# A change to a kernel

A Trainium2 kernel in Tile for eight cores. Each change is traced through the code before it is run; then its result is given, and at the end why.

## The inputs

From the reference program:

~~~python
kernel_name = 'mk_adaln_d2_jaxref_r8_c28d15'
~~~

The reference program's inputs, by name, type and shape, before any split over the cores:

~~~text
L0_attn_x: bfloat16 [16, 256, 128]
L0_attn_Wg: bfloat16 [1, 128]
L0_attn_bg: bfloat16 [1]
L0_attn_Wout: bfloat16 [128, 128]
L0_attn_bout: bfloat16 [128]
L0_ffn_m1: bfloat16 [128, 64]
L0_ffn_m2: bfloat16 [64, 8, 64]
L0_ffn_mb: bfloat16 [8, 64]
L0_ffn_w1: bfloat16 [128, 8, 64]
L0_ffn_w2: bfloat16 [64, 8, 128]
L0_ffn_b2: bfloat16 [128]
L0_c: bfloat16 [16, 128]
L0_wmod: bfloat16 [128, 768]
L1_attn_wq: bfloat16 [1024, 128]
L1_attn_wk: bfloat16 [1024, 128]
L1_attn_wv: bfloat16 [1024, 128]
L1_attn_wo: bfloat16 [128, 1024]
L1_ffn_U1: bfloat16 [128, 32]
L1_ffn_V1: bfloat16 [32, 512]
L1_ffn_b1: bfloat16 [512]
L1_ffn_U2: bfloat16 [512, 32]
L1_ffn_V2: bfloat16 [32, 128]
L1_ffn_b2: bfloat16 [128]
L1_c: bfloat16 [16, 128]
L1_wmod: bfloat16 [128, 768]
~~~

## The kernel

This version passes the check below.

~~~python
import ml_dtypes
import numpy as np
import concourse.bass as bass
import concourse.tile as tile
from concourse import mybir
BF = mybir.dt.bfloat16
F32 = mybir.dt.float32
I32 = mybir.dt.int32
ALU = mybir.AluOpType
AF = mybir.ActivationFunctionType
AX = mybir.AxisListType
NEG = -1.0e30
def input_shard_spec():
    s = ("core_a", "core_b", "hbm")
    return {
        "L0_attn_x": (s, None, None),
        "L0_c": (s, None),
        "L1_c": (s, None),
    }
def _consts():
    r = np.arange(128)
    eye = np.eye(128)
    imod = eye.copy()
    imod[0, :] = 1.0
    row0 = np.zeros((128, 128))
    row0[0, :] = 1.0
    n = r % 64
    o = (n % 8) * 8 + n // 8
    swp = (n // 8) * 8 + (n % 8 + 4) % 8
    src = np.where(r < 64, n, swp)
    dup = (src[:, None] == src[None, :]).astype(np.float64)
    inv = 1.0 / 10000.0 ** (np.arange(0, 64, 2) / 64.0)
    ang = np.arange(256)[None, :] * inv[:, None]
    cos = np.cos(ang)[o % 32]
    sin = np.sin(ang)[o % 32] * np.where(o < 32, 1.0, -1.0)[:, None]
    rope = np.where(r[:, None] < 64, cos, sin)
    tk = np.where(r[:, None] > r[None, :], NEG, 0.0)
    tq = np.where(r[None, :] > r[:, None], NEG, 0.0)
    cst = np.concatenate([eye, imod, row0, dup, rope, tk, tq], axis=1)
    return cst.astype(np.float32).astype(ml_dtypes.bfloat16)
def kernel(tc: tile.TileContext, ins: dict, outs: list) -> None:
    nc = tc.nc
    out = outs[0]
    cst_d = nc.inline_tensor(_consts(), name="cst")
    with (
        tc.sbuf_pool(name="con", bufs=1) as con,
        tc.sbuf_pool(name="wk", bufs=2) as wk,
        tc.psum_pool(name="pa", bufs=2) as pa,
        tc.psum_pool(name="pb", bufs=2) as pb,
        tc.tile_pool(name="dr", bufs=2, space=bass.MemoryType.DRAM) as dr,
    ):
        def mma(dt=F32, n=512):
            return pa.tile([128, n], dt, name="mma", tag="a")
        def mmb(dt=F32, n=512):
            return pb.tile([128, n], dt, name="mmb", tag="b")
        mmx = (mma, mmb)
        stp = {}
        s0_guard = tc.psum_pool(name="ps0", bufs=4)
        stp["s0"] = s0_guard.__enter__()
        def s0(dt=F32, n=512):
            return stp["s0"].tile([128, n], dt, name="s0", tag="s0")
        def st(dt=F32, n=1024):
            return stp["st"].tile([128, n], dt, name="st", tag="st")
        warm = con.tile([128, 1], F32, name="warm")
        nc.vector.memset(warm[:], 0.0)
        x_nat = con.tile([128, 2, 2, 128], BF, name="x_nat")
        cst = con.tile([128, 1024], BF, name="cst_sb")
        wmod = con.tile([128, 2, 768], BF, name="wmod")
        cols = con.tile([128, 5], BF, name="cols")
        cT = con.tile([128, 2, 2], BF, name="cT")
        def xload(b):
            nc.sync.dma_start(
                out=x_nat[:, b, :, :].rearrange("p i d -> p (i d)"),
                in_=ins["L0_attn_x"][b, :, :].rearrange("(p i) d -> p (i d)", i=2),
            )
        xload(0)
        nc.scalar.dma_start(out=cT[:, 0, :], in_=ins["L0_c"][:, :].rearrange("b k -> k b"))
        nc.scalar.dma_start(out=cT[:, 1, :], in_=ins["L1_c"][:, :].rearrange("b k -> k b"))
        xload(1)
        nc.scalar.activation(warm[:], warm[:], AF.Tanh)
        nc.sync.dma_start(out=wmod[:, 0, :], in_=ins["L0_wmod"][:, :])
        nc.sync.dma_start(out=cst[:, 0:128], in_=cst_d[:, 0:128])
        nc.gpsimd.dma_start(out=cols[:, 0:1], in_=ins["L0_attn_Wg"][:, :].rearrange("o d -> d o"))
        nc.gpsimd.dma_start(out=cols[:, 1:2], in_=ins["L0_attn_bg"][:].partition_broadcast(128))
        wout = con.tile([128, 128], BF, name="wout")
        nc.sync.dma_start(out=wout[:], in_=ins["L0_attn_Wout"][:, :])
        m1 = con.tile([128, 64], BF, name="m1")
        nc.sync.dma_start(out=m1[:], in_=ins["L0_ffn_m1"][:, :])
        m2 = con.tile([64, 512], BF, name="m2")
        nc.sync.dma_start(out=m2[:], in_=ins["L0_ffn_m2"][:, :, :].rearrange("l x y -> l (x y)"))
        w1 = con.tile([128, 512], BF, name="w1")
        nc.sync.dma_start(out=w1[:], in_=ins["L0_ffn_w1"][:, :, :].rearrange("l x y -> l (x y)"))
        w2n = con.tile([128, 4, 128], BF, name="w2n")
        for jj in range(2):
            nc.sync.dma_start(out=w2n[jj * 64 : (jj + 1) * 64, :, :], in_=ins["L0_ffn_w2"][:, jj::2, :])
        nc.sync.dma_start(out=wmod[:, 1, :], in_=ins["L1_wmod"][:, :])
        nc.sync.dma_start(out=cst[:, 128:1024], in_=cst_d[:, 128:1024])
        wn = con.tile([128, 3, 8, 128], BF, name="wn")
        for i, k in enumerate(("L1_attn_wq", "L1_attn_wk", "L1_attn_wv")):
            nc.sync.dma_start(out=wn[:, i, :, :], in_=ins[k][:, :].rearrange("(p j) d -> p j d", j=8))
        won = con.tile([128, 1024], BF, name="won")
        nc.sync.dma_start(out=won[:], in_=ins["L1_attn_wo"][:, :])
        ident = cst[:, 0:128]
        imod = cst[:, 128:256]
        row0 = cst[:, 256:384]
        dup = cst[:, 384:512]
        rope = cst[:, 512:768]
        tk = cst[:, 768:896]
        tq = cst[:, 896:1024]
        ident32 = con.tile([128, 128], F32, name="ident32")
        ones = con.tile([128, 128], BF, name="ones")
        mhalf = con.tile([128, 2], F32, name="mhalf")
        nc.vector.memset(mhalf[:], -0.5)
        nc.vector.memset(ones[:], 1.0)
        wrm = con.tile([128, 512], BF, name="wrm")
        nc.vector.memset(wrm[:], 0.0)
        for _ in range(5):
            pwm = s0()
            for _ in range(2):
                nc.tensor.matmul(pwm[:], lhsT=ones[:], rhs=wrm[:], start=True, stop=True)
        vt = {}
        for b in range(2):
            vt[b] = con.tile([128, 2, 16, 65], BF, name="vt%d" % b)
            nc.vector.memset(vt[b][:, :, :, 64:65], 1.0)
        pows = []
        last = {}
        def ln_stats(src_i, tagp):
            mv = wk.tile([128, 2, 2], F32, name="mv", tag="mv" + tagp)
            for i in range(2):
                s6 = wk.tile([128, 6], F32, name="s6", tag="s6" + tagp)
                nc.vector.bn_stats(s6[:], src_i(i))
                nc.vector.bn_aggr(mv[:, i, :], s6[:])
            rs = wk.tile([128, 2], F32, name="rs", tag="rs" + tagp)
            ve = wk.tile([128, 2], F32, name="ve", tag="ve" + tagp)
            last["ve"] = nc.vector.tensor_scalar(ve[:], mv[:, :, 1], 1e-5, None, ALU.add).ins
            pw = nc.gpsimd.tensor_tensor(rs[:], ve[:], mhalf[:], ALU.pow)
            pows.append(pw.ins)
            return mv, rs
        def ln_apply(dst, src_i, mv, rs):
            for i in range(2):
                last["apply"] = nc.vector.tensor_scalar(
                    dst[:, i, :], src_i(i), mv[:, i, 0:1], rs[:, i : i + 1], ALU.subtract, ALU.mult
                ).ins
        th = con.tile([128, 4], F32, name="th")
        cTf = cT[:].rearrange("k l b -> k (l b)")
        nc.scalar.activation(th[:], cTf, AF.Tanh, scale=0.5)
        sil = con.tile([128, 4], F32, name="sil")
        nc.vector.scalar_tensor_tensor(sil[:], th[:], 1.0, cTf, ALU.add, ALU.mult)
        sT = con.tile([128, 2, 4], BF, name="sT")
        nc.vector.tensor_scalar(sT[:, 0, :], sil[:], 0.5, None, ALU.mult)
        nc.vector.scalar_tensor_tensor(sT[:, 1, :], sil[:], 0.5, sT[:, 0, :], ALU.mult, ALU.subtract)
        modT = con.tile([128, 2, 6, 2], F32, name="modT")
        c1 = con.tile([128, 2, 2, 2], F32, name="c1")
        gcol = con.tile([128, 2, 2, 2], F32, name="gcol")
        dg = con.tile([128, 2, 2, 2, 128], BF, name="dg")
        gB = con.tile([128, 2, 2, 128], BF, name="gB")
        def mods(l):
            pmod = mma()
            for j in range(6):
                nc.tensor.matmul(
                    pmod[:, j * 4 : j * 4 + 4].rearrange("d (z b) -> d z b", z=2),
                    lhsT=wmod[:, l, j * 128 : (j + 1) * 128],
                    rhs=sT[:, :, 2 * l : 2 * l + 2],
                    start=(j == 0),
                    stop=True,
                    skip_group_check=True,
                )
            nc.vector.tensor_reduce(
                modT[:, l, :, :], pmod[:, 0:24].rearrange("d (j z b) -> d j b z", z=2, b=2), AX.X, ALU.add
            )
            nc.vector.tensor_scalar(c1[:, l, :, :], modT[:, l, 1::3, :], 1.0, None, ALU.add)
            g = modT[:, l, 2::3, :]
            sg = wk.tile([128, 2, 2], F32, name="sg")
            nc.vector.tensor_scalar(sg[:], g, 0.0, 2.0, ALU.is_ge, ALU.mult)
            ab = wk.tile([128, 2, 2], F32, name="ab")
            nc.vector.scalar_tensor_tensor(ab[:], g, -1.0, g, ALU.mult, ALU.max)
            nc.vector.tensor_scalar(ab[:], ab[:], 0.25, None, ALU.max)
            nc.vector.scalar_tensor_tensor(gcol[:, l, :, :], sg[:], -1.0, ab[:], ALU.add, ALU.mult)
        def diags(l, g):
            for b in range(2):
                nc.vector.tensor_scalar(dg[:, l, g, b, :], ident, gcol[:, l, g, b : b + 1], None, ALU.mult)
            if g == 1:
                pg = mmb()
                nc.tensor.matmul(
                    pg[:, 0:256],
                    lhsT=ones[:],
                    rhs=dg[:, l, 1, :, :].rearrange("k b e -> k (b e)"),
                    start=True,
                    stop=True,
                )
                nc.scalar.copy(gB[:, l, :, :].rearrange("k b e -> k (b e)"), pg[:, 0:256])
        bgh = con.tile([128, 1], F32, name="bgh")
        woutT = con.tile([128, 2, 128], BF, name="woutT")
        M32 = con.tile([128, 512], F32, name="M32")
        w2g = con.tile([128, 2, 4, 128], BF, name="w2g")
        mbB = con.tile([128, 512], BF, name="mbB")
        res0 = {}
        def w_out():
            nc.vector.tensor_scalar(bgh[:], cols[:, 1:2], 0.5, None, ALU.mult)
            diags(0, 0)
            pw = mmb()
            nc.tensor.matmul(
                pw[:, 0:256],
                lhsT=wout[:],
                rhs=dg[:, 0, 0, :, :].rearrange("k b e -> k (b e)"),
                start=True,
                stop=True,
            )
            nc.scalar.activation(woutT[:].rearrange("k b e -> k (b e)"), pw[:, 0:256], AF.Copy, scale=0.5)
            nc.vector.tensor_copy(ident32[:], ident)
        def w_ffn0():
            ptm = mma(BF, 1024)
            nc.tensor.transpose(ptm[0:64, 0:128], m1[:], ident)
            m1T = con.tile([64, 128], BF, name="m1T")
            nc.scalar.copy(m1T[:], ptm[0:64, 0:128])
            pM = mmb()
            nc.tensor.matmul(pM[:], lhsT=m1T[:], rhs=m2[:], start=True, stop=True)
            nc.scalar.copy(M32[:], pM[:])
            diags(0, 1)
        def w_gate():
            for b in range(2):
                nc.vector.tensor_tensor(
                    w2g[:, b, :, :], w2n[:], gB[:, 0, b, :].unsqueeze(1).to_broadcast([128, 4, 128]), ALU.mult
                )
        def l0(b):
            mm = mmx[b]
            mv, rs = ln_stats(lambda i: x_nat[:, b, i, :], "a")
            yield
            xn0 = wk.tile([128, 2, 128], BF, name="xn")
            ln_apply(xn0, lambda i: x_nat[:, b, i, :], mv, rs)
            yield
            pt = mm(BF, 1024)
            for i in range(2):
                nc.tensor.transpose(pt[:, i * 128 : (i + 1) * 128], xn0[:, i, :], ident)
            h0 = wk.tile([128, 256], BF, name="h0")
            nc.scalar.activation(
                h0[:].rearrange("d (p i) -> d i p", i=2),
                pt[:, 0:256].rearrange("d (i p) -> d i p", i=2),
                AF.Identity,
                bias=modT[:, 0, 0, b : b + 1],
                scale=c1[:, 0, 0, b : b + 1],
            )
            pz = mm()
            nc.tensor.matmul(pz[:, 0:256], lhsT=cols[:, 0:1].to_broadcast([128, 128]), rhs=h0[:], start=True, stop=True)
            tg = wk.tile([128, 256], F32, name="tg")
            nc.scalar.activation(tg[:], pz[:, 0:256], AF.Tanh, bias=bgh[:], scale=0.5)
            yield
            ga = wk.tile([128, 256], F32, name="ga")
            nc.vector.tensor_scalar(ga[:], tg[:], -0.5, 0.5, ALU.mult, ALU.add)
            gx = wk.tile([128, 256], F32, name="gx")
            nc.vector.scalar_tensor_tensor(gx[:], tg[:], 1.0, h0[:], ALU.add, ALU.mult)
            H2 = wk.tile([128, 256], BF, name="H2")
            last["scan"] = nc.vector.tensor_tensor_scan(H2[:], ga[:], gx[:], 0.0, ALU.mult, ALU.add).ins
            yield
            px = mm()
            for i in range(2):
                o = px[:, i * 128 : (i + 1) * 128]
                nc.tensor.matmul(o, lhsT=ident, rhs=x_nat[:, b, i, :], start=(i == 0), stop=False, skip_group_check=True)
                nc.tensor.matmul(
                    o,
                    lhsT=cols[:, 2:3].to_broadcast([128, 128]),
                    rhs=dg[:, 0, 0, b, :],
                    start=False,
                    stop=False,
                    skip_group_check=True,
                )
            for i in range(2):
                o = px[:, i * 128 : (i + 1) * 128]
                nc.tensor.matmul(o, lhsT=H2[:, i::2], rhs=woutT[:, b, :], start=False, stop=True, skip_group_check=True)
            x1 = wk.tile([128, 2, 128], F32, name="x1")
            nc.scalar.copy(x1[:].rearrange("p i d -> p (i d)"), px[:, 0:256])
            mv, rs = ln_stats(lambda i: x1[:, i, :], "b")
            yield
            xn1 = wk.tile([128, 2, 128], F32, name="xn1")
            ln_apply(xn1, lambda i: x1[:, i, :], mv, rs)
            pt = mm()
            for i in range(2):
                nc.tensor.transpose(pt[:, i * 128 : (i + 1) * 128], xn1[:, i, :], ident32[:])
            hf = wk.tile([128, 256], F32, name="hf")
            nc.scalar.activation(
                hf[:], pt[:, 0:256], AF.Identity, bias=modT[:, 0, 3, b : b + 1], scale=c1[:, 0, 1, b : b + 1]
            )
            hhi = wk.tile([128, 256], BF, name="hhi")
            last["hhi"] = nc.vector.tensor_copy(hhi[:], hf[:]).ins
            yield
            ams = []
            for i in range(2):
                sl = slice(i * 128, (i + 1) * 128)
                plg = s0()[:]
                pmid = s0()[:]
                nc.tensor.matmul(plg, lhsT=ident, rhs=mbB[:], start=True, stop=False)
                nc.tensor.matmul(plg, lhsT=hf[:, sl], rhs=M32[:], start=False, stop=True)
                nc.tensor.matmul(pmid, lhsT=hhi[:, sl], rhs=w1[:], start=True, stop=True)
                mx = wk.tile([128, 8], F32, name="mx")
                lg3 = plg.rearrange("t (x y) -> t x y", x=8)
                nc.vector.tensor_reduce(mx[:], lg3, AX.X, ALU.max)
                oh = wk.tile([128, 512], BF, name="oh")
                nc.vector.tensor_tensor(
                    oh[:].rearrange("t (x y) -> t x y", x=8),
                    lg3,
                    mx[:].unsqueeze(2).to_broadcast([128, 8, 64]),
                    ALU.is_ge,
                )
                rl = wk.tile([128, 512], BF, name="rl")
                nc.scalar.activation(rl[:], pmid, AF.Relu)
                am = wk.tile([128, 512], BF, name="am")
                (nc.gpsimd if i == 0 else nc.vector).tensor_tensor(am[:], oh[:], rl[:], ALU.mult)
                ams.append(am)
                yield
            pres = mm()
            for i in range(2):
                nc.tensor.matmul(
                    pres[:, i * 128 : (i + 1) * 128],
                    lhsT=cols[:, 3:4].to_broadcast([128, 128]),
                    rhs=dg[:, 0, 1, b, :],
                    start=(i == 0),
                    stop=False,
                    skip_group_check=True,
                )
            for i in range(2):
                am = ams[i]
                pat = mm(BF, 1024)
                for c in range(4):
                    nc.tensor.transpose(pat[:, c * 128 : (c + 1) * 128], am[:, c * 128 : (c + 1) * 128], ident)
                aT = wk.tile([128, 4, 128], BF, name="aT")
                nc.scalar.copy(aT[:].rearrange("f c t -> f (c t)"), pat[:, 0:512])
                for c in range(4):
                    nc.tensor.matmul(
                        pres[:, i * 128 : (i + 1) * 128],
                        lhsT=aT[:, c, :],
                        rhs=w2g[:, b, c, :],
                        start=False,
                        stop=(c == 3),
                        skip_group_check=True,
                    )
                yield
            x2 = con.tile([128, 2, 128], F32, name="x2_%d" % b)
            nc.vector.tensor_tensor(
                x2[:].rearrange("p i d -> p (i d)"), pres[:, 0:256], x1[:].rearrange("p i d -> p (i d)"), ALU.add
            )
            mv, rs = ln_stats(lambda i: x2[:, i, :], "c")
            yield
            xn = wk.tile([128, 2, 128], BF, name="xn2")
            ln_apply(xn, lambda i: x2[:, i, :], mv, rs)
            pt = mm(BF, 1024)
            for i in range(2):
                nc.tensor.transpose(pt[:, i * 128 : (i + 1) * 128], xn[:, i, :], ident)
            h2 = con.tile([128, 256], BF, name="h2_%d" % b)
            nc.scalar.activation(
                h2[:].rearrange("d (p i) -> d i p", i=2),
                pt[:, 0:256].rearrange("d (i p) -> d i p", i=2),
                AF.Identity,
                bias=modT[:, 1, 0, b : b + 1],
                scale=c1[:, 1, 0, b : b + 1],
            )
            res0[b] = (x2, h2)
            yield
        wqk = con.tile([128, 2, 16, 2, 64], BF, name="wqk")
        wvT = con.tile([128, 1024], BF, name="wvT")
        woT = con.tile([128, 8, 2, 128], BF, name="woT")
        w1c = con.tile([128, 512], BF, name="w1c")
        w2c = con.tile([128, 4, 2, 128], BF, name="w2c")
        b1B = con.tile([128, 512], BF, name="b1B")
        def l1_wqkv(i):
            pw3 = s0(BF, 1024)
            for hf in range(2):
                for j in range(hf * 4, hf * 4 + 4):
                    nc.tensor.transpose(pw3[:, j * 128 : (j + 1) * 128], wn[:, i, j, :], ident)
                js = slice(hf * 4, hf * 4 + 4)
                if i < 2:
                    src = pw3[:, hf * 512 : hf * 512 + 512].rearrange("d (j h r) -> d h j r", j=4, r=8)
                    for v in range(2):
                        dst = wqk[:, i, :, v, :].rearrange("d h (j r) -> d h j r", j=8)[:, :, js, :]
                        nc.scalar.copy(dst, src)
                else:
                    nc.scalar.copy(
                        wvT[:].rearrange("d (p j) -> d p j", j=8)[:, :, js],
                        pw3[:, hf * 512 : hf * 512 + 512].rearrange("d (j p) -> d p j", j=4),
                    )
        def l1_wo(q):
            pw4 = s0()
            for j in range(2):
                nc.tensor.matmul(
                    pw4[:, j * 256 : (j + 1) * 256],
                    lhsT=won[:, (q * 2 + j) * 128 : (q * 2 + j + 1) * 128],
                    rhs=dg[:, 1, 0, :, :].rearrange("k b e -> k (b e)"),
                    start=(j == 0),
                    stop=True,
                    skip_group_check=True,
                )
            nc.scalar.copy(woT[:, q * 2 : q * 2 + 2, :, :].rearrange("k j b e -> k (j b e)"), pw4[:])
        u1 = con.tile([128, 32], BF, name="u1")
        v1 = con.tile([32, 512], BF, name="v1")
        u2 = con.tile([128, 4, 32], BF, name="u2")
        v2 = con.tile([32, 128], BF, name="v2")
        def l1_loads():
            nc.sync.dma_start(out=u1[:], in_=ins["L1_ffn_U1"][:, :])
            nc.sync.dma_start(out=v1[:], in_=ins["L1_ffn_V1"][:, :])
            nc.sync.dma_start(out=u2[:], in_=ins["L1_ffn_U2"][:, :].rearrange("(c p) r -> p c r", p=128))
            nc.sync.dma_start(out=v2[:], in_=ins["L1_ffn_V2"][:, :])
            nc.gpsimd.dma_start(out=cols[:, 4:5], in_=ins["L1_ffn_b2"][:].unsqueeze(1))
            nc.gpsimd.dma_start(out=b1B[:], in_=ins["L1_ffn_b1"][:].partition_broadcast(128))
        uT = con.tile([32, 640], BF, name="uT")
        v2g = con.tile([32, 2, 128], BF, name="v2g")
        def wf_a():
            pu = s0(BF, 1024)
            nc.tensor.transpose(pu[0:32, 0:128], u1[:], ident)
            for c in range(4):
                nc.tensor.transpose(pu[0:32, 128 + c * 128 : 256 + c * 128], u2[:, c, :], ident)
            nc.vector.tensor_copy(uT[:], pu[0:32, 0:640])
            nc.vector.tensor_tensor(
                v2g[:], v2[:].unsqueeze(1).to_broadcast([32, 2, 128]), gB[0:32, 1, :, :], ALU.mult
            )
        def wf_b():
            pw1 = s0()
            nc.tensor.matmul(pw1[:], lhsT=uT[:, 0:128], rhs=v1[:], start=True, stop=True)
            nc.scalar.copy(w1c[:], pw1[:])
        def wf_c(q):
            pw2 = s0()
            for c in range(2):
                nc.tensor.matmul(
                    pw2[:, c * 256 : (c + 1) * 256],
                    lhsT=uT[:, 128 + (q * 2 + c) * 128 : 256 + (q * 2 + c) * 128],
                    rhs=v2g[:].rearrange("r b e -> r (b e)"),
                    start=(c == 0),
                    stop=True,
                    skip_group_check=True,
                )
            nc.scalar.copy(w2c[:, q * 2 : q * 2 + 2, :, :].rearrange("k j b e -> k (j b e)"), pw2[:])
        rcl = con.tile([128, 2, 8, 4], F32, name="rcl")
        qst, kd = {}, {}
        for b in range(2):
            qst[b] = con.tile([128, 16, 256], BF, name="qst%d" % b)
            kd[b] = con.tile([128, 16, 256], BF, name="kd%d" % b)
        ropb = rope.unsqueeze(1).to_broadcast([128, 2, 256])
        kps = {}
        def proj(b, j):
            h2 = res0[b][1]
            for w in range(2):
                pd = mma()
                for u in range(2):
                    nc.tensor.matmul(
                        pd[:, u * 256 : (u + 1) * 256],
                        lhsT=wqk[:, w, 2 * j + u, :, :].rearrange("d v o -> d (v o)"),
                        rhs=h2[:],
                        start=(u == 0),
                        stop=True,
                        skip_group_check=True,
                    )
                pd3 = pd[:].rearrange("p (u t) -> p u t", u=2)
                if w == 0:
                    nc.vector.tensor_tensor(qst[b][:, 2 * j : 2 * j + 2, :], pd3, ropb, ALU.mult)
                else:
                    kp = wk.tile([128, 2, 256], BF, name="kp", bufs=3)
                    nc.vector.tensor_tensor(kp[:], pd3, ropb, ALU.mult)
                    kps[b, j] = kp
            if j < 4:
                kt, hf2 = j % 2, j // 2
                pv = mmb()
                nc.tensor.matmul(
                    pv[:],
                    lhsT=h2[:, kt * 128 : (kt + 1) * 128],
                    rhs=wvT[:, hf2 * 512 : (hf2 + 1) * 512],
                    start=True,
                    stop=True,
                )
                nc.scalar.copy(
                    vt[b][:, kt, hf2 * 8 : hf2 * 8 + 8, 0:64], pv[:].rearrange("t (h d) -> t h d", d=64)
                )
        def kdup(b, j):
            pk = mmb()
            nc.tensor.matmul(
                pk[:], lhsT=dup, rhs=kps.pop((b, j))[:].rearrange("p u t -> p (u t)"), start=True, stop=True
            )
            nc.scalar.copy(kd[b][:, 2 * j : 2 * j + 2, :].rearrange("p u t -> p (u t)"), pk[:])
        def max_pass(b, mt):
            nc.vector.memset(mt[:, :, 128:256], 0.0)
            nc.vector.tensor_copy(mt[:, :, 0:128], tk.unsqueeze(1).to_broadcast([128, 16, 128]))
            nc.vector.tensor_copy(mt[:, :, 256:384], tk.unsqueeze(1).to_broadcast([128, 16, 128]))
            mneg = wk.tile([128, 2, 16], BF, name="mneg")
            for j in range(8):
                for t in range(2):
                    p1 = mma()
                    p1v = p1[:].rearrange("q (h k) -> q h k", h=2)
                    for h in range(2):
                        nc.tensor.matmul(
                            p1v[:, h, 0 : 128 * (t + 1)],
                            lhsT=qst[b][:, 2 * j + h, t * 128 : (t + 1) * 128],
                            rhs=kd[b][:, 2 * j + h, 0 : 128 * (t + 1)],
                            start=(h == 0),
                            stop=False,
                            skip_group_check=True,
                        )
                    nc.tensor.matmul(
                        p1v[:, :, 128 * t : 128 * (t + 1)],
                        lhsT=ident,
                        rhs=tq.unsqueeze(1).to_broadcast([128, 2, 128]),
                        start=False,
                        stop=True,
                        skip_group_check=True,
                    )
                    nc.vector.tensor_reduce(
                        mneg[:, t, j * 2 : j * 2 + 2], p1v[:, :, 0 : 128 * (t + 1)], AX.X, ALU.max, negate=True
                    )
            pmt = mma(BF, 1024)
            nc.tensor.transpose(pmt[0:32, 0:128], mneg[:].rearrange("q t h -> q (t h)"), ident)
            mrow = wk.tile([32, 128], BF, name="mrow")
            nc.vector.tensor_copy(mrow[:], pmt[0:32, 0:128])
            md = dr.tile([32, 128], BF, name="md")
            nc.sync.dma_start(out=md[:], in_=mrow[:])
            nc.sync.dma_start(out=mt[0:1, :, 0:128], in_=md[0:16, :].unsqueeze(0))
            nc.sync.dma_start(out=mt[0:1, :, 128:256], in_=md[16:32, :].unsqueeze(0))
            nc.sync.dma_start(out=mt[0:1, :, 256:384], in_=md[16:32, :].unsqueeze(0))
        pes, ons, oTs = {}, {}, {}
        def smax(b, j, mt=None):
            ps = st()
            psA = ps[:, 0:512].rearrange("k (s h q) -> k h s q", s=2, h=2)
            psB = ps[:, 512:768].rearrange("k (h q) -> k h q", h=2)
            hs = slice(2 * j, 2 * j + 2)
            if mt is not None:
                nc.tensor.matmul(
                    psA,
                    lhsT=imod,
                    rhs=mt[:, hs, 0:256].rearrange("k h (s q) -> k h s q", s=2),
                    start=True,
                    stop=False,
                    skip_group_check=True,
                )
                nc.tensor.matmul(
                    psB, lhsT=imod, rhs=mt[:, hs, 256:384], start=True, stop=False, skip_group_check=True
                )
            for h in range(2):
                first = mt is None and h == 0
                nc.tensor.matmul(
                    psA[:, h, :, :],
                    lhsT=kd[b][:, 2 * j + h, 0:128],
                    rhs=qst[b][:, 2 * j + h, :].rearrange("k (s q) -> k s q", s=2),
                    start=first,
                    stop=True,
                    skip_group_check=True,
                )
                nc.tensor.matmul(
                    psB[:, h, :],
                    lhsT=kd[b][:, 2 * j + h, 128:256],
                    rhs=qst[b][:, 2 * j + h, 128:256],
                    start=first,
                    stop=True,
                    skip_group_check=True,
                )
            pe = wk.tile([128, 768], BF, name="pe", bufs=4)
            pes[b, j] = pe
            last["exp"] = nc.scalar.activation(pe[:], ps[:, 0:768], AF.Exp, scale=0.125).ins
            dgv = pe[:].rearrange("k (g c) -> k g c", g=3)[:, 0::2, :].rearrange("k g (h q) -> k g h q", h=2)
            nc.gpsimd.affine_select(
                out=dgv,
                in_=dgv,
                pattern=[[0, 2], [0, 2], [1, 128]],
                compare_op=ALU.is_ge,
                fill=0.0,
                base=0,
                channel_multiplier=-1,
            )
        def pvm(b, j):
            if j == 0:
                ons[b] = wk.tile([128, 2, 1024], BF, name="on")
                oTs[b] = wk.tile([128, 8, 256], BF, name="oT")
            on, oT, pe = ons[b], oTs[b], pes.pop((b, j))
            pv = mmb()
            for h in range(2):
                hh = 2 * j + h
                o0 = pv[:, (h * 2) * 65 : (h * 2) * 65 + 65]
                o1 = pv[:, (h * 2 + 1) * 65 : (h * 2 + 1) * 65 + 65]
                for k, (o, lo, kt) in enumerate(
                    (
                        (o0, h * 128, 0),
                        (o1, 256 + h * 128, 0),
                        (o1, 512 + h * 128, 1),
                    )
                ):
                    nc.tensor.matmul(
                        o,
                        lhsT=pe[:, lo : lo + 128],
                        rhs=vt[b][:, kt, hh, :],
                        start=(h == 0 and k == 0),
                        stop=(k != 1),
                        skip_group_check=True,
                    )
            pvv = pv[:, 0:260].rearrange("q (h t e) -> q t h e", h=2, t=2)
            rc = rcl[:, b, j, :].rearrange("q (t h) -> q t h", t=2)
            nc.vector.reciprocal(rc, pvv[:, :, :, 64])
            nc.vector.tensor_tensor(
                on[:, :, j * 128 : (j + 1) * 128].rearrange("q t (h d) -> q t h d", h=2),
                pvv[:, :, :, 0:64],
                rc.unsqueeze(3).to_broadcast([128, 2, 2, 64]),
                ALU.mult,
            )
        def otr(b, j, eng):
            on, oT = ons[b], oTs[b]
            pot = mmb(BF, 1024)
            for jj in range(2):
                for t in range(2):
                    c = (j - 1 + jj) * 128
                    nc.tensor.transpose(
                        pot[:, jj * 256 + t * 128 : jj * 256 + t * 128 + 128], on[:, t, c : c + 128], ident
                    )
            dst = oT[:, j - 1 : j + 1, :].rearrange("d j q -> d (j q)")
            if eng == 0:
                nc.scalar.copy(dst, pot[:, 0:512])
            else:
                nc.vector.tensor_copy(dst, pot[:, 0:512])
        res1 = {}
        def post(b):
            x2, oT = res0[b][0], oTs[b]
            px3 = mma()
            for j in range(8):
                for i in range(2):
                    nc.tensor.matmul(
                        px3[:, i * 128 : (i + 1) * 128],
                        lhsT=oT[:, j, i::2],
                        rhs=woT[:, j, b, :],
                        start=(j == 0 and i == 0),
                        stop=(j == 7),
                        skip_group_check=True,
                    )
            x3 = wk.tile([128, 2, 128], F32, name="x3")
            nc.vector.tensor_tensor(
                x3[:].rearrange("p i d -> p (i d)"), px3[:, 0:256], x2[:].rearrange("p i d -> p (i d)"), ALU.add
            )
            mv, rs = ln_stats(lambda i: x3[:, i, :], "d")
            yield
            xn = wk.tile([128, 2, 128], BF, name="xn3")
            ln_apply(xn, lambda i: x3[:, i, :], mv, rs)
            pt = mma(BF, 1024)
            for i in range(2):
                nc.tensor.transpose(pt[:, i * 128 : (i + 1) * 128], xn[:, i, :], ident)
            h3 = wk.tile([128, 256], BF, name="h3")
            nc.vector.tensor_scalar(
                h3[:], pt[:, 0:256], c1[:, 1, 1, b : b + 1], modT[:, 1, 3, b : b + 1], ALU.mult, ALU.add
            )
            res1[b] = (x3, h3)
            yield
        fin = con.tile([128, 2, 256], BF, name="fin")
        def l1_f(b, x3, h3):
            pg1 = st()
            gl = wk.tile([128, 4, 256], BF, name="gl")
            for c in range(4):
                nc.tensor.matmul(
                    pg1[:, c * 256 : (c + 1) * 256],
                    lhsT=b1B[:, c * 128 : (c + 1) * 128],
                    rhs=row0[:, 0:1].to_broadcast([128, 256]),
                    start=(c % 2 == 0),
                    stop=False,
                    skip_group_check=True,
                )
            for c in range(4):
                nc.tensor.matmul(
                    pg1[:, c * 256 : (c + 1) * 256],
                    lhsT=w1c[:, c * 128 : (c + 1) * 128],
                    rhs=h3[:],
                    start=False,
                    stop=True,
                    skip_group_check=True,
                )
            with tc.issue_after(last["exp"]):
                for u in range(2):
                    nc.scalar.activation(
                        gl[:, 2 * u : 2 * u + 2, :].rearrange("f c t -> f (c t)"),
                        pg1[:, u * 512 : (u + 1) * 512],
                        AF.Gelu_apprx_tanh,
                    )
            px4 = mma()
            for i in range(2):
                nc.tensor.matmul(
                    px4[:, i * 128 : (i + 1) * 128],
                    lhsT=cols[:, 4:5].to_broadcast([128, 128]),
                    rhs=dg[:, 1, 1, b, :],
                    start=(i == 0),
                    stop=False,
                    skip_group_check=True,
                )
            for c in range(4):
                for i in range(2):
                    nc.tensor.matmul(
                        px4[:, i * 128 : (i + 1) * 128],
                        lhsT=gl[:, c, i * 128 : (i + 1) * 128],
                        rhs=w2c[:, c, b, :],
                        start=False,
                        stop=(c == 3),
                        skip_group_check=True,
                    )
            nc.vector.tensor_tensor(
                fin[:, b, :], px4[:, 0:256], x3[:].rearrange("p i d -> p (i d)"), ALU.add
            )
        gens = [l0(0), l0(1)]
        def step():
            for g in gens:
                next(g)
        step()
        mods(0)
        with tc.issue_after(pows[1]):
            nc.gpsimd.dma_start(out=cols[:, 2:3], in_=ins["L0_attn_bout"][:].unsqueeze(1))
            nc.gpsimd.dma_start(
                out=mbB[:], in_=ins["L0_ffn_mb"][:, :].rearrange("x y -> (x y)").partition_broadcast(128)
            )
            nc.gpsimd.dma_start(out=cols[:, 3:4], in_=ins["L0_ffn_b2"][:].unsqueeze(1))
            l1_loads()
        step()
        with tc.issue_after(last["apply"]):
            w_out()
        step()
        step()
        with tc.issue_after(last["scan"]):
            w_ffn0()
        step()
        with tc.issue_after(last["ve"]):
            w_gate()
        for i in range(3):
            l1_wqkv(i)
        step()
        with tc.issue_after(last["hhi"]):
            mods(1)
            diags(1, 0)
            diags(1, 1)
        for k in range(6):
            step()
        for q in range(4):
            l1_wo(q)
        wf_a()
        wf_b()
        for q in range(2):
            wf_c(q)
        s0_guard.__exit__(None, None, None)
        st_guard = tc.psum_pool(name="pst", bufs=2)
        stp["st"] = st_guard.__enter__()
        seq = [(b, j) for b in range(2) for j in range(8)]
        fill = {}
        pg0 = post(0)
        fill[11] = [lambda: next(pg0)]
        fill[12] = [lambda: next(pg0)]
        for g in range(-3, 20):
            if g + 3 < 16:
                proj(*seq[g + 3])
            if 0 <= g + 2 < 16:
                kdup(*seq[g + 2])
            if 0 <= g < 16:
                smax(*seq[g])
            if 0 <= g - 2 < 16:
                pvm(*seq[g - 2])
            if 0 <= g - 3 < 16 and g % 2 == 0:
                otr(*seq[g - 3], int(g == 18))
            for f in fill.get(g, ()):
                f()
        for _ in post(1):
            pass
        rfl = rcl[:].rearrange("q b j m -> q (b j m)")
        rmn = con.tile([128, 2], F32, name="rmn")
        nc.vector.tensor_reduce(rmn[:, 0:1], rfl, AX.X, ALU.min)
        nc.vector.tensor_reduce(rmn[:, 1:2], rfl, AX.X, ALU.max)
        rok = con.tile([128, 2], BF, name="rok")
        nc.vector.tensor_scalar(rok[:, 0:1], rmn[:, 0:1], 1e-20, None, ALU.is_ge)
        nc.vector.scalar_tensor_tensor(rok[:, 1:2], rmn[:, 1:2], 1e20, rok[:, 0:1], ALU.is_le, ALU.mult)
        pfl = mmb()
        nc.tensor.matmul(pfl[:, 0:2], lhsT=ones[:], rhs=rok[:], start=True, stop=True)
        flag = con.tile([128, 1], I32, name="flag")
        nc.vector.tensor_scalar(flag[:], pfl[:, 1:2], 127.5, None, ALU.is_ge)
        l1_f(0, *res1[0])
        l1_f(1, *res1[1])
        fv = nc.values_load(flag[0:1, 0:1], min_val=0, max_val=1)
        with tc.If(fv == 0):
            mt = con.tile([128, 16, 384], BF, name="mt")
            for b in range(2):
                max_pass(b, mt)
                for j in range(8):
                    smax(b, j, mt)
                    pvm(b, j)
                    if j % 2 == 1:
                        otr(b, j, 0)
                for _ in post(b):
                    pass
                l1_f(b, *res1[b])
        every = con.tile([128, 8, 512], BF, name="every")
        with tc.collective(replica_groups=[list(range(8))], shared_outs=[every[:]], sems=1) as cc:
            (recv,) = cc.sems
            cc.remote_dma_broadcast_einops(
                every[:], fin[:].rearrange("p b f -> p (b f)"), remote_sem=recv, repeat="R p f -> S p R f"
            )
            cc.wait_inc(recv, 16, acquire=[every[:]])
        for b in range(2):
            eng = nc.sync if b == 0 else nc.scalar
            eng.dma_start(
                out=out[:, :, :].rearrange("(r c) (p i) d -> c p r (i d)", c=2, i=2)[b],
                in_=every[:, :, b * 256 : (b + 1) * 256],
            )
        st_guard.__exit__(None, None, None)
~~~

## The check

Each version is built for the chip and then run in the instruction-level simulator with its race detector on. The run must end, and the outputs must be finite and agree with the reference within bounds. A version can fail by a data race, a semaphore race, a deadlock, NaN or inf, wrong values, a read of memory that it has not written, or a refusal by the build. The simulator fills memory that was never written with NaN and refuses most reads of bytes that still belong to an earlier tile. Tile gives a tile its slot at its first write; tiles of one tag take their slots in the order in which the code first writes them, while other ready work may be reordered; a deadlock over slots is found when the kernel is built.

## Change 1, to the kernel above

~~~diff
--- before.py
+++ after.py
@@ -55,7 +55,9 @@
             return pb.tile([128, n], dt, name="mmb", tag="b")
         mmx = (mma, mmb)
         stp = {}
-        s0_guard = tc.psum_pool(name="ps0", bufs=4)
+        wm_guard = tc.psum_pool(name="pwm", bufs=1)
+        wmp = wm_guard.__enter__()
+        s0_guard = tc.psum_pool(name="ps0", bufs=3)
         stp["s0"] = s0_guard.__enter__()
         def s0(dt=F32, n=512):
             return stp["s0"].tile([128, n], dt, name="s0", tag="s0")
@@ -114,10 +116,17 @@
         nc.vector.memset(ones[:], 1.0)
         wrm = con.tile([128, 512], BF, name="wrm")
         nc.vector.memset(wrm[:], 0.0)
-        for _ in range(5):
-            pwm = s0()
-            for _ in range(2):
-                nc.tensor.matmul(pwm[:], lhsT=ones[:], rhs=wrm[:], start=True, stop=True)
+        pwm = wmp.tile([128, 512], F32, name="pwm")
+        def spin(n, after=None, width=512):
+            def go():
+                for _ in range(n):
+                    nc.tensor.matmul(pwm[:, 0:width], lhsT=ones[:], rhs=wrm[:, 0:width], start=True, stop=True)
+            if after is None:
+                go()
+            else:
+                with tc.issue_after(after):
+                    go()
+        spin(13)
         vt = {}
         for b in range(2):
             vt[b] = con.tile([128, 2, 16, 65], BF, name="vt%d" % b)
@@ -157,14 +166,14 @@
         def mods(l):
             pmod = mma()
             for j in range(6):
-                nc.tensor.matmul(
+                last["pe"] = nc.tensor.matmul(
                     pmod[:, j * 4 : j * 4 + 4].rearrange("d (z b) -> d z b", z=2),
                     lhsT=wmod[:, l, j * 128 : (j + 1) * 128],
                     rhs=sT[:, :, 2 * l : 2 * l + 2],
                     start=(j == 0),
                     stop=True,
                     skip_group_check=True,
-                )
+                ).ins
             nc.vector.tensor_reduce(
                 modT[:, l, :, :], pmod[:, 0:24].rearrange("d (j z b) -> d j b z", z=2, b=2), AX.X, ALU.add
             )
@@ -196,7 +205,6 @@
         mbB = con.tile([128, 512], BF, name="mbB")
         res0 = {}
         def w_out():
-            nc.vector.tensor_scalar(bgh[:], cols[:, 1:2], 0.5, None, ALU.mult)
             diags(0, 0)
             pw = mmb()
             nc.tensor.matmul(
@@ -209,14 +217,13 @@
             nc.scalar.activation(woutT[:].rearrange("k b e -> k (b e)"), pw[:, 0:256], AF.Copy, scale=0.5)
             nc.vector.tensor_copy(ident32[:], ident)
         def w_ffn0():
-            ptm = mma(BF, 1024)
+            ptm = s0(BF, 1024)
             nc.tensor.transpose(ptm[0:64, 0:128], m1[:], ident)
             m1T = con.tile([64, 128], BF, name="m1T")
             nc.scalar.copy(m1T[:], ptm[0:64, 0:128])
-            pM = mmb()
+            pM = s0()
             nc.tensor.matmul(pM[:], lhsT=m1T[:], rhs=m2[:], start=True, stop=True)
             nc.scalar.copy(M32[:], pM[:])
-            diags(0, 1)
         def w_gate():
             for b in range(2):
                 nc.vector.tensor_tensor(
@@ -231,7 +238,7 @@
             yield
             pt = mm(BF, 1024)
             for i in range(2):
-                nc.tensor.transpose(pt[:, i * 128 : (i + 1) * 128], xn0[:, i, :], ident)
+                last["pe"] = nc.tensor.transpose(pt[:, i * 128 : (i + 1) * 128], xn0[:, i, :], ident).ins
             h0 = wk.tile([128, 256], BF, name="h0")
             nc.scalar.activation(
                 h0[:].rearrange("d (p i) -> d i p", i=2),
@@ -241,7 +248,9 @@
                 scale=c1[:, 0, 0, b : b + 1],
             )
             pz = mm()
-            nc.tensor.matmul(pz[:, 0:256], lhsT=cols[:, 0:1].to_broadcast([128, 128]), rhs=h0[:], start=True, stop=True)
+            last["pz"] = nc.tensor.matmul(
+                pz[:, 0:256], lhsT=cols[:, 0:1].to_broadcast([128, 128]), rhs=h0[:], start=True, stop=True
+            ).ins
             tg = wk.tile([128, 256], F32, name="tg")
             nc.scalar.activation(tg[:], pz[:, 0:256], AF.Tanh, bias=bgh[:], scale=0.5)
             yield
@@ -454,19 +463,17 @@
                     kp = wk.tile([128, 2, 256], BF, name="kp", bufs=3)
                     nc.vector.tensor_tensor(kp[:], pd3, ropb, ALU.mult)
                     kps[b, j] = kp
-            if j < 4:
-                kt, hf2 = j % 2, j // 2
-                pv = mmb()
-                nc.tensor.matmul(
-                    pv[:],
-                    lhsT=h2[:, kt * 128 : (kt + 1) * 128],
-                    rhs=wvT[:, hf2 * 512 : (hf2 + 1) * 512],
-                    start=True,
-                    stop=True,
-                )
-                nc.scalar.copy(
-                    vt[b][:, kt, hf2 * 8 : hf2 * 8 + 8, 0:64], pv[:].rearrange("t (h d) -> t h d", d=64)
-                )
+        def vproj(b, kt, hf2):
+            h2 = res0[b][1]
+            pv = mmb()
+            nc.tensor.matmul(
+                pv[:],
+                lhsT=h2[:, kt * 128 : (kt + 1) * 128],
+                rhs=wvT[:, hf2 * 512 : (hf2 + 1) * 512],
+                start=True,
+                stop=True,
+            )
+            nc.scalar.copy(vt[b][:, kt, hf2 * 8 : hf2 * 8 + 8, 0:64], pv[:].rearrange("t (h d) -> t h d", d=64))
         def kdup(b, j):
             pk = mmb()
             nc.tensor.matmul(
@@ -609,6 +616,8 @@
             else:
                 nc.vector.tensor_copy(dst, pot[:, 0:512])
         res1 = {}
+        x3t = [con.tile([128, 2, 128], F32, name="x3_%d" % b) for b in range(2)]
+        h3t = [con.tile([128, 256], BF, name="h3_%d" % b) for b in range(2)]
         def post(b):
             x2, oT = res0[b][0], oTs[b]
             px3 = mma()
@@ -622,7 +631,7 @@
                         stop=(j == 7),
                         skip_group_check=True,
                     )
-            x3 = wk.tile([128, 2, 128], F32, name="x3")
+            x3 = x3t[b]
             nc.vector.tensor_tensor(
                 x3[:].rearrange("p i d -> p (i d)"), px3[:, 0:256], x2[:].rearrange("p i d -> p (i d)"), ALU.add
             )
@@ -633,7 +642,7 @@
             pt = mma(BF, 1024)
             for i in range(2):
                 nc.tensor.transpose(pt[:, i * 128 : (i + 1) * 128], xn[:, i, :], ident)
-            h3 = wk.tile([128, 256], BF, name="h3")
+            h3 = h3t[b]
             nc.vector.tensor_scalar(
                 h3[:], pt[:, 0:256], c1[:, 1, 1, b : b + 1], modT[:, 1, 3, b : b + 1], ALU.mult, ALU.add
             )
@@ -661,13 +670,12 @@
                     stop=True,
                     skip_group_check=True,
                 )
-            with tc.issue_after(last["exp"]):
-                for u in range(2):
-                    nc.scalar.activation(
-                        gl[:, 2 * u : 2 * u + 2, :].rearrange("f c t -> f (c t)"),
-                        pg1[:, u * 512 : (u + 1) * 512],
-                        AF.Gelu_apprx_tanh,
-                    )
+            for u in range(2):
+                nc.scalar.activation(
+                    gl[:, 2 * u : 2 * u + 2, :].rearrange("f c t -> f (c t)"),
+                    pg1[:, u * 512 : (u + 1) * 512],
+                    AF.Gelu_apprx_tanh,
+                )
             px4 = mma()
             for i in range(2):
                 nc.tensor.matmul(
@@ -696,7 +704,10 @@
             for g in gens:
                 next(g)
         step()
-        mods(0)
+        next(gens[0])
+        with tc.issue_after(last["apply"]):
+            mods(0)
+        spin(4, last["pe"])
         with tc.issue_after(pows[1]):
             nc.gpsimd.dma_start(out=cols[:, 2:3], in_=ins["L0_attn_bout"][:].unsqueeze(1))
             nc.gpsimd.dma_start(
@@ -704,15 +715,19 @@
             )
             nc.gpsimd.dma_start(out=cols[:, 3:4], in_=ins["L0_ffn_b2"][:].unsqueeze(1))
             l1_loads()
-        step()
+        next(gens[1])
+        nc.vector.tensor_scalar(bgh[:], cols[:, 1:2], 0.5, None, ALU.mult)
+        next(gens[0])
         with tc.issue_after(last["apply"]):
             w_out()
+        next(gens[1])
+        spin(2, last["pe"])
+        w_ffn0()
         step()
-        step()
-        with tc.issue_after(last["scan"]):
-            w_ffn0()
+        spin(2, last["pz"])
         step()
         with tc.issue_after(last["ve"]):
+            diags(0, 1)
             w_gate()
         for i in range(3):
             l1_wqkv(i)
@@ -730,13 +745,16 @@
         for q in range(2):
             wf_c(q)
         s0_guard.__exit__(None, None, None)
+        wm_guard.__exit__(None, None, None)
         st_guard = tc.psum_pool(name="pst", bufs=2)
         stp["st"] = st_guard.__enter__()
         seq = [(b, j) for b in range(2) for j in range(8)]
         fill = {}
-        pg0 = post(0)
-        fill[11] = [lambda: next(pg0)]
-        fill[12] = [lambda: next(pg0)]
+        pg = [post(0), post(1)]
+        for k, g in enumerate((0, 1, 2, 3, 5, 6, 7, 8)):
+            fill[g] = [lambda k=k: vproj(k // 4, k % 2, (k // 2) % 2)]
+        fill[11] = [lambda: next(pg[0])]
+        fill[12] = [lambda: next(pg[0])]
         for g in range(-3, 20):
             if g + 3 < 16:
                 proj(*seq[g + 3])
@@ -750,45 +768,53 @@
                 otr(*seq[g - 3], int(g == 18))
             for f in fill.get(g, ()):
                 f()
-        for _ in post(1):
-            pass
-        rfl = rcl[:].rearrange("q b j m -> q (b j m)")
-        rmn = con.tile([128, 2], F32, name="rmn")
-        nc.vector.tensor_reduce(rmn[:, 0:1], rfl, AX.X, ALU.min)
-        nc.vector.tensor_reduce(rmn[:, 1:2], rfl, AX.X, ALU.max)
-        rok = con.tile([128, 2], BF, name="rok")
-        nc.vector.tensor_scalar(rok[:, 0:1], rmn[:, 0:1], 1e-20, None, ALU.is_ge)
-        nc.vector.scalar_tensor_tensor(rok[:, 1:2], rmn[:, 1:2], 1e20, rok[:, 0:1], ALU.is_le, ALU.mult)
-        pfl = mmb()
-        nc.tensor.matmul(pfl[:, 0:2], lhsT=ones[:], rhs=rok[:], start=True, stop=True)
-        flag = con.tile([128, 1], I32, name="flag")
-        nc.vector.tensor_scalar(flag[:], pfl[:, 1:2], 127.5, None, ALU.is_ge)
+        mt = con.tile([128, 16, 384], BF, name="mt")
+        def flag(b):
+            rfl = rcl[:, b, :, :].rearrange("q j m -> q (j m)")
+            rmn = con.tile([128, 2], F32, name="rmn%d" % b)
+            nc.vector.tensor_reduce(rmn[:, 0:1], rfl, AX.X, ALU.min)
+            nc.vector.tensor_reduce(rmn[:, 1:2], rfl, AX.X, ALU.max)
+            rok = con.tile([128, 2], BF, name="rok%d" % b)
+            nc.vector.tensor_scalar(rok[:, 0:1], rmn[:, 0:1], 1e-20, None, ALU.is_ge)
+            nc.vector.scalar_tensor_tensor(rok[:, 1:2], rmn[:, 1:2], 1e20, rok[:, 0:1], ALU.is_le, ALU.mult)
+            pfl = mmb()
+            nc.tensor.matmul(pfl[:, 0:2], lhsT=ones[:], rhs=rok[:], start=True, stop=True)
+            fl = con.tile([128, 1], I32, name="flag%d" % b)
+            nc.vector.tensor_scalar(fl[:], pfl[:, 1:2], 127.5, None, ALU.is_ge)
+            return fl
+        def redo(b):
+            max_pass(b, mt)
+            for j in range(8):
+                smax(b, j, mt)
+                pvm(b, j)
+                if j % 2 == 1:
+                    otr(b, j, 0)
+            for _ in post(b):
+                pass
+        every = con.tile([128, 2, 8, 256], BF, name="every")
+        def gather(b):
+            with tc.collective(replica_groups=[list(range(8))], shared_outs=[every[:, b, :, :]], sems=1) as cc:
+                (recv,) = cc.sems
+                cc.remote_dma_broadcast_einops(
+                    every[:, b, :, :], fin[:, b, :], remote_sem=recv, repeat="R p f -> S p R f"
+                )
+                cc.wait_inc(recv, 16, acquire=[every[:, b, :, :]])
+            nc.sync.dma_start(
+                out=out[:, :, :].rearrange("(r c) (p i) d -> c p r (i d)", c=2, i=2)[b],
+                in_=every[:, b, :, :],
+            )
+        fva = nc.values_load(flag(0)[0:1, 0:1], min_val=0, max_val=1)
+        with tc.If(fva == 0):
+            redo(0)
+        next(pg[1])
         l1_f(0, *res1[0])
+        gather(0)
+        next(pg[1])
+        flb = flag(1)
         l1_f(1, *res1[1])
-        fv = nc.values_load(flag[0:1, 0:1], min_val=0, max_val=1)
-        with tc.If(fv == 0):
-            mt = con.tile([128, 16, 384], BF, name="mt")
-            for b in range(2):
-                max_pass(b, mt)
-                for j in range(8):
-                    smax(b, j, mt)
-                    pvm(b, j)
-                    if j % 2 == 1:
-                        otr(b, j, 0)
-                for _ in post(b):
-                    pass
-                l1_f(b, *res1[b])
-        every = con.tile([128, 8, 512], BF, name="every")
-        with tc.collective(replica_groups=[list(range(8))], shared_outs=[every[:]], sems=1) as cc:
-            (recv,) = cc.sems
-            cc.remote_dma_broadcast_einops(
-                every[:], fin[:].rearrange("p b f -> p (b f)"), remote_sem=recv, repeat="R p f -> S p R f"
-            )
-            cc.wait_inc(recv, 16, acquire=[every[:]])
-        for b in range(2):
-            eng = nc.sync if b == 0 else nc.scalar
-            eng.dma_start(
-                out=out[:, :, :].rearrange("(r c) (p i) d -> c p r (i d)", c=2, i=2)[b],
-                in_=every[:, :, b * 256 : (b + 1) * 256],
-            )
+        fvb = nc.values_load(flb[0:1, 0:1], min_val=0, max_val=1)
+        with tc.If(fvb == 0):
+            redo(1)
+            l1_f(1, *res1[1])
+        gather(1)
         st_guard.__exit__(None, None, None)
~~~

### Trace

1. Hunks in order.
 - PSUM: pool `pwm` (1 buf) is added and `ps0` goes from 4 to 3 bufs.
 - Warm-up: one tile `pwm`, written by `spin`.
 - `mods`, `l0`: `.ins` handles are saved.
 - `w_out` loses the `bgh` write. `w_ffn0` uses tag s0 and loses `diags(0, 1)`.
 - `proj` loses the V projection, now `vproj`.
 - `x3`, `h3` become `con` tiles per batch.
 - `l1_f` loses `issue_after(last["exp"])`.
 - The startup sequence is reordered, and `wm_guard` closes after `s0_guard`.
 - `fill` schedules `vproj`; `pg` holds both post generators.
 - The tail gets a flag, `If` and collective per batch. `every` is `[128, 2, 8, 256]`; `mt` moves out of the `If`.

2. PSUM count. In the first phase pa 2 + pb 2 + pwm 1 + ps0 3 = 8 banks of 2 KiB. Later `st` has 1024 fp32 = 4 KiB = 2 banks, times 2 bufs = 4, plus 4 = 8. The exits run s0, then wm, the reverse of entry. This fits exactly.

3. Does `pwm` hazard anything? All its writers are TensorE matmuls (13, 4, 2, 2) with `start=True`. None is read. The Trainium skill's tensor engine page says matmuls start and complete in program order, so the overwrites are ordered. `wrm` and `ones` are memset before. Each spin edge points at an earlier TensorE instruction: for `spin(4, last["pe"])` the last `mods(0)` matmul, since only the apply phase of `gens[0]` had run; for the next, the b=1 transpose; for `last["pz"]`, the b=1 gate matmul. Every edge points backwards, so there is no cycle.

4. Three s0 slots. `ptm`, `pM`, then three `pw3`, then `plg`, `pmid` pairs. With plg in A, pmid in B and the next plg in C, the next pmid waits for A or B, whichever is free first: A is freed by the reduce and `oh` on VectorE, B by the Relu on ScalarE. Those need only matmuls already issued. `ptm` is freed by a ScalarE copy. At most two s0 tiles are needed at once by one chain, so no circular wait forms.

5. Generator phases. `step()` runs stats on both; `next(gens[0])`, `next(gens[1])` run apply; again one each runs transposes and gate; `step()` runs the scan; `step()` runs px and x1. That is five phases, as before, then one step and six more. Is `bgh` written before its read? `nc.vector.tensor_scalar(bgh[:], ...)` stands before the second `next(gens[0])`, which reads `bias=bgh[:]`. `modT` comes from `mods(0)`, earlier still. `woutT` and `dg[:, 0, 0]` come from `w_out` before px; `ident32` before the fp32 transpose.

6. `diags(0, 1)` moved under `last["ve"]`. It writes `dg[:, 0, 1]` and `gB[:, 0]`. Readers are `w_gate`, the next line, and `pres`, phases later. `M32` is written in `w_ffn0` before the logits. Its edges point to an earlier VectorE instruction. All reads follow their writes.

7. Tag a and b rotation at startup: a gets pmod, pt, pz; b gets `pw`, pt, pz of b=1. The third a tile waits for pmod, freed by `tensor_reduce` into `modT`, which needs only pmod. The b tile `pw` is freed by the ScalarE copy.

8. `vproj` timing. k=0..3 at g=0..3 give (kt, hf2) = (0,0), (1,0), (0,1), (1,1) for b=0. `pvm` of (0,0) runs at g=2 and needs heads 0–1, both kt: done at g=0, 1. Heads 8 on start with j=4 at g=6: done at g=2, 3. For b=1, k=4..7 at g=5..8; its first `pvm` is at g=10. The default `k=k` binds each trip. Column 64 of `vt` is the early memset. The projection's b-tag tile is released by its own copy. No read precedes its write.

9. Post generators. `pg[0]` advances at g=11, 12; `otr` for (0,7) is at g=10. `pg[1]` starts after the first `If`, when `oTs[1]` is complete from g=18.

10. Can the first redo block on slots? `oT` has 2 bufs: batch 0, batch 1, then the redo's tile. Batch 1's is still live, read by `next(pg[1])` after the `If`. Batch 0's last read was `px3` at g=11, so the redo tile takes that slot. `on` of both batches is finished by g=18. The `pe` tiles are all popped and consumed. No deadlock.

11. State crossing the `If`. `l1_f(0, *res1[0])` reads `x3t[0]`, `h3t[0]`; both paths write these same tiles, the skipped path through `pg[0]`. Had they stayed rotating wk tiles, Python would have kept the redo's tile, unwritten when the branch is skipped; `x3 = x3t[b]` closes that. `mt` is first written inside an `If` and again in the second; each `max_pass` writes columns 0:128, 128:256 and 256:384 on all partitions, so the second use needs nothing from the first. Its tag has a single tile.

12. Flags. `rcl[:, b, :, :]` is [128, 8, 4], flattened to 32 contiguous values. `flag(0)` precedes the redo. `flag(1)` follows all (1, j) reciprocals. The bf16 `rok` sum of 128 ones reaches 128 > 127.5 in fp32 PSUM.

13. Gathers. `fin[:, b, :]` is [128, 256]; `every[:, b]` is [128, 8, 256]; the output view is [p, r, 256]. Shapes agree. Gather 0 reads `fin[:, 0]` while `l1_f(1)` writes `fin[:, 1]`: disjoint. `gather(1)` lands in `every[:, 1]`, disjoint from the store reading `every[:, 0]`. Each collective asks for its own `sems=1` and waits for 16 from eight senders, the same count as before with half the bytes. The collective's internals are not printed. Every core meets both gathers in the same order outside any `If`, so a core in a redo only delays its peers.

14. Removed `issue_after(last["exp"])` carried table grouping only; the data order of Gelu rests on `pg1`. SBUF: `x3t` and `h3t` take 3072 B and replace wk tiles of 2×1024 + 2×512 = 3072 B; `every` stays 8192 B, `mt` 12288 B. Growth is a few small tiles.

15. Weighing: no certain fault was found. The riskiest new accesses are the second collective on the same tile and `mt` spanning two `If`s; `shared_outs=[every[:, b, :, :]]` with its own semaphore closes the first as far as printed, and the full rewrite in `max_pass` the second. The forecast is a pass.

Verdict before the run: it passes the check (chance of passing: 77 in 100).

### Result

The version passed the check.

## Why change 1 passed

A near version read memory that it had not written, or went out of bounds:

~~~text
concourse.bass_interp.WorkerFailure: Worker process crashed during simulation: 1 (exit code 1), 2 (exit code 1), 3 (exit code 1), 4 (exit code 1), 5 (exit code 1), 6 (exit code 1), 7 (exit code 1), 8 (exit code 1)
Worker 1 raised RuntimeError: Attempt to read data for sbuf tensor bgh_186 (id: 33) accessed memory that's uninitialized
(The other workers' errors are in this exception's `raised`, and on stderr.)
~~~

From that version to this one:

~~~diff
--- before.py
+++ after.py
@@ -206,5 +206,4 @@
         res0 = {}
         def w_out():
-            nc.vector.tensor_scalar(bgh[:], cols[:, 1:2], 0.5, None, ALU.mult)
             diags(0, 0)
             pw = mmb()
@@ -618,4 +617,6 @@
                 nc.vector.tensor_copy(dst, pot[:, 0:512])
         res1 = {}
+        x3t = [con.tile([128, 2, 128], F32, name="x3_%d" % b) for b in range(2)]
+        h3t = [con.tile([128, 256], BF, name="h3_%d" % b) for b in range(2)]
         def post(b):
             x2, oT = res0[b][0], oTs[b]
@@ -631,5 +632,5 @@
                         skip_group_check=True,
                     )
-            x3 = wk.tile([128, 2, 128], F32, name="x3")
+            x3 = x3t[b]
             nc.vector.tensor_tensor(
                 x3[:].rearrange("p i d -> p (i d)"), px3[:, 0:256], x2[:].rearrange("p i d -> p (i d)"), ALU.add
@@ -642,5 +643,5 @@
             for i in range(2):
                 nc.tensor.transpose(pt[:, i * 128 : (i + 1) * 128], xn[:, i, :], ident)
-            h3 = wk.tile([128, 256], BF, name="h3")
+            h3 = h3t[b]
             nc.vector.tensor_scalar(
                 h3[:], pt[:, 0:256], c1[:, 1, 1, b : b + 1], modT[:, 1, 3, b : b + 1], ALU.mult, ALU.add
@@ -716,4 +717,5 @@
             l1_loads()
         next(gens[1])
+        nc.vector.tensor_scalar(bgh[:], cols[:, 1:2], 0.5, None, ALU.mult)
         next(gens[0])
         with tc.issue_after(last["apply"]):
~~~

The easiest place to break was the startup reorder. `w_out` used to write `bgh`, and the gate phase of `l0` reads it in `nc.scalar.activation(tg[:], pz[:, 0:256], AF.Tanh, bias=bgh[:], scale=0.5)`. Change 1 issues that phase for batch 0 before `w_out()`. Tile derives a dependency from the accesses traced so far, so a write that the code places after the read cannot feed it.

The line `nc.vector.tensor_scalar(bgh[:], cols[:, 1:2], 0.5, None, ALU.mult)`, placed after `next(gens[1])` and before the second `next(gens[0])`, keeps the read behind the write. The near version left that line inside `w_out`. All eight workers crashed, and worker 1's error, the only one printed, names `bgh_186` as uninitialized; the reader is the batch 0 Tanh, since of the two reads of `bgh` it alone precedes `w_out`. In the kernel before the change, `w_out()` ran before the phase that reads `bgh`.

The near version also kept `x3` and `h3` in rotating `wk` tiles. With `redo(0)` inside an `If`, `res1[0]` would name the tiles traced in that arm. `x3t[b]` and `h3t[b]` give both paths the same tiles. The message does not reach that point, so this second fault was not run.

On a chip. No chip run of this version is shown, and a pass in the simulator leaves that open.

The trace in hindsight. The forecast was right. Step 5 decided it: it placed the `bgh` write before the second `next(gens[0])`, the placement that the near version lacked. Step 11 closed the tiles that cross the `If`. Step 13 left the collective's internals open: each of the eight senders adds 2 to every receiver's semaphore, 16 in all, and `cc.wait_inc` holds this core's later accesses of `every[:, b, :, :]`.

To carry over. When a generator phase is moved ahead of a helper, check every tile the phase reads, bias operands included, for a write that the code now places earlier; and check that tiles used after an `If` are the same on both paths.
